# A change to a kernel

A Trainium2 kernel in raw Bass. Each change is traced through the code before it is run; then its result is given, and at the end why.

## The inputs

From the reference program:

~~~python
kernel_name = 'mk_recurrent_d1_jaxref_r8_b737e2'
~~~

The reference program's inputs, by name, type and shape:

~~~text
L0_attn_x: float32 [4, 1024, 256]
L0_attn_Wq: float32 [256, 256]
L0_attn_Wk: float32 [256, 256]
L0_attn_Wv: float32 [256, 256]
L0_attn_Wu: float32 [256, 256]
L0_attn_Wo: float32 [256, 256]
L0_ffn_gate_w: float32 [16, 256]
L0_ffn_sgate_w: float32 [1, 256]
L0_ffn_w13: float32 [16, 352, 256]
L0_ffn_w2: float32 [16, 256, 176]
L0_ffn_shared_gate_up_w: float32 [1408, 256]
L0_ffn_shared_down_w: float32 [256, 704]
~~~

## The kernel

This version passes the check below. Parts that the changes do not touch are left out, as marked.

~~~python
from contextlib import ExitStack
import concourse.bass as bass
from concourse import mybir
ALU = mybir.AluOpType
ACT = mybir.ActivationFunctionType
AX = mybir.AxisListType
F32 = mybir.dt.float32
R32 = mybir.dt.float32r
I32 = mybir.dt.int32
P = 128
HALF = P // 2
H = 256
KC = H // P
T = 256
S = T // P
HEAD = 16
E = 16
I = 176
SHARED = 4
NE = E + SHARED
IR = I - P
EPS = 1e-5
TOPK = 4
NONE = -3.0e38
MAGIC = float(0x5F3759DF)
CK, CV, CU, CG, CQ = 0, 256, 512, 768, 786
NG = CQ - CG
# ... lines 28 to 30 left out
NW = CD + 2 * H
NTOKENS = 4096
MAXTILE = NTOKENS * TOPK // T + E
NTILE = MAXTILE + 4
KI, KM, KL, KE, KR = 0, P, 2 * P, 3 * P, 3 * P + E
NCONST = KR + NTILE
def build(nc, x, wproj, wo, wffn, consts, out):
    NT = out.shape[0] // P
    NU = NT // S
    NB = 4
    UB = NU // NB
    TB = UB * S
    CAP = NU * T + T
    with ExitStack() as top:
        def psum(name, ctx):
            return ctx.enter_context(nc.psum_tensor(name, [P, 512], F32))
        def sem(name, ctx):
            return ctx.enter_context(nc.semaphore(name))
        def sb(name, shape, dt, ctx):
            return ctx.enter_context(nc.sbuf_tensor(name, shape, dt))
        xg = nc.dram_tensor("xg", (E * CAP, H), F32, kind="Internal").ap()
        yg = nc.dram_tensor("yg", (MAXTILE * T, H), F32, kind="Internal").ap()
        xnd = nc.dram_tensor("xnd", (NU * T, H), F32, kind="Internal").ap()
        xT_hi = sb("xT_hi", [P, KC, NU * T], R32, top)
        xT_lo = sb("xT_lo", [P, KC, NU * T], R32, top)
        s_sb = sb("s_sb", [P, NT, H], F32, top)
        ident = sb("ident", [P, P], F32, top)
        route = {
# ... lines 59 to 64 left out
            "first": sb("first", [P, E + 1], I32, top),
# ... lines 66 to 69 left out
        attention(nc, sb, psum, sem, x_v, wproj, wo, consts, xnd, xg, xT_hi, xT_lo, s_sb, route, ident, NT, NB, UB, TB, CAP)
        with ExitStack() as mid:
            wsh_hi = sb("wsh_hi", [P, SHARED, NW], R32, mid)
            wsh_lo = sb("wsh_lo", [P, SHARED, NW], R32, mid)
            routed_experts(nc, sb, psum, sem, wffn, consts, xg, yg, route, wsh_hi, wsh_lo, ident, CAP)
            shared_and_finish(nc, sb, psum, sem, wsh_hi, wsh_lo, x_v, yg, xT_hi, xT_lo, s_sb, route, out_v, NT, NU)
# ... lines 76 to 84 left out
def attention(nc, sb, psum, sem, x_v, wproj, wo, consts, xnd, xg, xT_hi, xT_lo, s_sb, route, ident, NT, NB, UB, TB, CAP):
    DEAL = 16 * TOPK * TB
    with ExitStack() as ctx:
# ... lines 88 to 121 left out
        at = sb("at", [P, 2, H], F32, ctx)
# ... lines 123 to 131 left out
        before = sb("before", [P, TB + 1, E], F32, ctx)
# ... lines 133 to 186 left out
        with nc.Block() as block:
# ... lines 188 to 281 left out
            def _(dve):
# ... lines 283 to 321 left out
                with dve.Fori(0, NB) as b:
# ... lines 323 to 352 left out
                    dve.sem_inc(dve_passed, 1)
# ... lines 354 to 372 left out
                    dve.sem_inc(dve_passed, 1)
# ... lines 374 to 376 left out
                    dve.sem_inc(rows_ready, 1)
                    for t in range(TB):
# ... lines 379 to 381 left out
                        nc.vector.tensor_tensor(u_sb[:, t, :], psKV[t % 2][:, 0:H], u_sb[:, t, :], ALU.mult).then_inc(p_done, 1)
# ... lines 383 to 386 left out
                    def split_a(t):
                        dve.wait_ge(ah_ready, b * TB + t + 1)
                        nc.vector.tensor_tensor(aT_lo[:, t % 2].rearrange("p k t -> p (k t)"), psT[t % 2][:, 0:H],
                                                f32(aT_hi[:, t % 2].rearrange("p k t -> p (k t)")),
                                                ALU.subtract).then_inc(as_ready, 1)
                    for t in range(TB):
                        if t >= 2:
                            dve.wait_ge(aT_ps, b * TB + t - 1)
                        nc.vector.tensor_tensor(
# ... lines 396 to 398 left out
                            ALU.mult).then_inc(at_ready, 1)
# ... lines 400 to 405 left out
                nc.vector.tensor_copy(route["count_i"][:, :], before[:, 0, :]).then_inc(counts_ready, 1)
            @block.tensor
            def _(pe):
                def transpose_x(p):
                    for k in range(KC):
                        for s in range(S):
                            last = nc.tensor.transpose(psX[:, k * T + s * P:k * T + (s + 1) * P],
                                                       xn[:, p, s, k * P:(k + 1) * P], ident[:, :])
                    last.then_inc(xT_ps, 1)
                def products(out, lhs, rhs):
                    i = 0
                    for k in range(len(lhs)):
                        (ah, al), (bh, bl) = lhs[k], rhs[k]
                        for a, c in ((ah, bh), (ah, bl), (al, bh)):
                            last = nc.tensor.matmul(out, a, c, start=i == 0, stop=i == 3 * len(lhs) - 1)
# ... lines 421 to 428 left out
                with pe.Fori(0, NB) as b:
                    for u in range(UB):
# ... lines 431 to 442 left out
                        for s in range(S):
                            for k in range(KC):
# ... lines 445 to 449 left out
                                last = nc.tensor.matmul(psUG[s][:, 0:H + NG], xl, wh, start=False, stop=k == KC - 1)
                            last.then_inc(ug_ps, 1)
                        for c in range(KC):
                            last = products(psQ[:, c * T:(c + 1) * T], [wcols(k, CQ + c * P, P) for k in range(KC)],
                                            [xcols(k, 0, T) for k in range(KC)])
                        last.then_inc(q_ps, 1)
                        pe.wait_ge(kvl_ready, n * S + S)
                        for s in range(S):
                            for c in range(KC):
                                kk = slice(c * P, (c + 1) * P)
                                for i, (a, v) in enumerate(((k_hi, v_hi), (k_hi, v_lo), (k_lo, v_hi))):
                                    last = nc.tensor.matmul(psA[c][:, 0:P], a[:, s, kk], v[:, s, kk],
                                                            start=u == 0 and s == 0 and i == 0,
                                                            stop=u == UB - 1 and s == S - 1 and i == 2)
                    last.then_inc(kva_ps, 1)
# ... lines 465 to 470 left out
                    for t in range(TB):
                        if t >= 2:
                            pe.wait_ge(p_done, b * TB + t - 1)
                        for c in range(KC):
                            last = products(psKV[t % 2][:, c * P:(c + 1) * P],
                                            [(q_hi[:, c, t * P:(t + 1) * P], q_lo[:, c, t * P:(t + 1) * P])],
                                            [(kv_hi[:, c], kv_lo[:, c])])
                        last.then_inc(o_ps, 1)
# ... lines 479 to 484 left out
                    for t in range(TB):
                        pe.wait_ge(at_ready, b * TB + t + 1)
                        for k in range(KC):
                            last = nc.tensor.transpose(psT[t % 2][:, k * P:(k + 1) * P], at[:, t % 2, k * P:(k + 1) * P],
                                                       ident[:, :])
                        last.then_inc(aT_ps, 1)
                        if t:
                            head_out(t - 1)
                    head_out(TB - 1)
# ... lines 494 to 565 stand in the diff
    start = consts_sb[:, :]
    link(nc.vector.tensor_scalar(tile_i[:, :], route["count"][:, :], T - 1.0, None, ALU.add))
    link(nc.vector.tensor_scalar(tile_i[:, :], tile_i[:, :], T.bit_length() - 1, None, ALU.logical_shift_right))
    link(nc.vector.tensor_scalar(tiles[:, :], tile_i[:, :], 1.0, None, ALU.max))
# ... lines 570 to 572 left out
    link(nc.vector.tensor_copy(route["first"][:, :], firstf[:, :]))
# ... lines 574 to 582 left out
def split_weights(nc, pool, raw, w_hi, w_lo, own, n, done):
    nc.gpsimd.tensor_copy(w_hi, raw).then_inc(own, 1)
    pool.wait_ge(own, n)
    nc.gpsimd.tensor_tensor(w_lo[:, 0:CD + H], raw[:, 0:CD + H], f32(w_hi[:, 0:CD + H]), ALU.subtract)
    nc.gpsimd.tensor_tensor(w_lo[0:HALF, CD + H:NW], raw[0:HALF, CD + H:NW], f32(w_hi[0:HALF, CD + H:NW]),
                            ALU.subtract).then_inc(done, 1)
def routed_experts(nc, sb, psum, sem, wffn, consts, xg, yg, route, wsh_hi, wsh_lo, ident, CAP):
    with ExitStack() as ctx:
        RING = 4
        w_raw = sb("w_raw", [P, 2, NW], F32, ctx)
        w_hi = sb("w_hi", [P, 2, NW], R32, ctx)
        w_lo = sb("w_lo", [P, 2, NW], R32, ctx)
        ring = sb("ring", [P, RING, S, H], F32, ctx)
        rows = sb("rows", [P, S, H], F32, ctx)
        x_hi = sb("x_hi", [P, KC, 2 * T], R32, ctx)
        x_lo = sb("x_lo", [P, KC, 2 * T], R32, ctx)
        y = sb("y", [P, 2, S * H], F32, ctx)
        zero = sb("e_zero", [P, S, H], F32, ctx)
        start = sb("start", [P, NTILE], F32, ctx)
        ebase = sb("e_ebase", [P, E], F32, ctx)
        tmp = {"tile_i": sb("tile_i", [P, E], I32, ctx), "tiles": sb("tiles", [P, E], F32, ctx),
# ... lines 604 to 610 stand in the diff
        tables = sem("e_tables", ctx)
# ... lines 612 to 617 stand in the diff
        xT_ps = sem("e_xT_ps", ctx)
        xh_ready = sem("e_xh_ready", ctx)
        xs_ready = sem("e_xs_ready", ctx)
        y_ready = sem("e_y_ready", ctx)
        stored = sem("e_stored", ctx)
        cleared = sem("e_cleared", ctx)
        own = sem("e_dve_own", ctx)
        passed = {k: sem(f"e_passed_{k}", ctx) for k in ("dve", "act", "pool", "sp")}
# ... lines 626 to 640 left out
        with nc.Block() as block:
            @block.sync
            def _(sp):
                sp.sem_inc(stored, 32)
                sp.dma_start(start[:, :], consts[:, KR:KR + NTILE]).then_inc(s_c, 16)
                sp.dma_start(ebase[:, :], consts[:, KE:KE + E]).then_inc(s_c, 16)
                sp.wait_ge(tables, 1)
                def load(g, slot):
                    row = sp.value_load(route["tile_row"][0:1, bass.ds(g, 1)], min_val=0, max_val=E * CAP - T)
                    sp.dma_start(ring[:, slot], xg[bass.ds(row, T), :].rearrange("(s p) h -> p s h", p=P)).then_inc(landed, 16)
# ... lines 651 to 653 left out
                tiles = sp.value_load(route["first"][0:1, E:E + 1], min_val=1, max_val=NTILE - 4)
                with sp.Fori(0, tiles) as g:
                    sp.sem_inc(cleared, 16)
                    sp.wait_ge(copied, g + 1)
                    sp.sem_inc(passed["sp"], 1)
# ... lines 659 to 671 stand in the diff
                sp.wait_ge(cleared, MAXTILE * 16)
                sp.wait_ge(stored, tiles * 16 + 32)
                sp.sem_inc(passed["sp"], 1)
            @block.gpsimd
            def _(pool):
                for p in range(2):
                    pool.dma_start(w_raw[:, p], wffn[p]).then_inc(w_in[p], 16)
# ... lines 679 to 708 stand in the diff
                act.wait_ge(tables, 1)
                def high_x(g):
                    act.wait_ge(xT_ps, g + 1)
                    act.sem_inc(passed["act"], 1)
                    nc.scalar.copy(x_hi[:, :, bass.ds((g % 2) * T, T)],
                                   psX[:, :].rearrange("p (k t) -> p k t", k=KC)).then_inc(xh_ready, 1)
                def result(g):
                    act.wait_ge(ffn.down_ps, g + 2)
                    act.wait_ge(stored, g * 16 + 16)
# ... lines 718 to 729 stand in the diff
                over_experts(expert)(act)
                expert(E - 1, 1, False)
                tiles = act.value_load(route["first"][0:1, E:E + 1], min_val=1, max_val=NTILE - 4)
                result(tiles - 1)
            @block.vector
            def _(dve):
                n_own = [0]
                def link(ins):
                    ins.then_inc(own, 1)
                    n_own[0] += 1
                    dve.wait_ge(own, n_own[0])
                dve.wait_ge(s_c, 32)
                nc.vector.memset(zero[:, :, :], 0.0)
                tile_tables(nc, dve, link, start, route, tmp).then_inc(tables, 1)
                dve.wait_ge(tables, 1)
                link(nc.vector.tensor_tensor(route["shift"][:, :], tmp["firstf"][:, 0:E], ebase[:, :], ALU.subtract))
                ffn.start_vector(nc)
                nc.vector.sem_inc(y_ready, 1)
# ... lines 748 to 754 stand in the diff
                    dve.wait_ge(xh_ready, g + 1)
# ... lines 756 to 767 stand in the diff
                over_experts(expert)(dve)
                expert(E - 1, 1, False)
            @block.tensor
            def _(pe):
                ffn.start_tensor(pe)
                pe.wait_ge(tables, 1)
                def transpose(g):
                    pe.wait_ge(copied, g + 1)
                    for k in range(KC):
                        for s in range(S):
# ... lines 778 to 801 stand in the diff
                tiles = pe.value_load(route["first"][0:1, E:E + 1], min_val=1, max_val=NTILE - 4)
                down(tiles - 1, 1)
def shared_and_finish(nc, sb, psum, sem, wsh_hi, wsh_lo, x_v, yg, xT_hi, xT_lo, s_sb, route, out_v, NT, NU):
    with ExitStack() as ctx:
# ... lines 806 to 809 left out
        gate = sb("gate", [P, NT], F32, ctx)
        weight = sb("weight", [P, TOPK, NT], F32, ctx)
        row4 = sb("row4", [P, NT, TOPK], I32, ctx)
        row_u = sb("row_u", [P, 2, S * TOPK], I32, ctx)
        ye = sb("ye", [P, 2, S, TOPK, H], F32, ctx)
        xf = sb("xf", [P, 2, S, H], F32, ctx)
# ... lines 816 to 823 stand in the diff
        w4_ready = sem("s_w4_ready", ctx)
        x_in = [sem(f"s_x_in{i}", ctx) for i in range(2)]
        y_out = [sem(f"s_y_out{i}", ctx) for i in range(2)]
        ye_in = [sem(f"s_ye_in{i}", ctx) for i in range(2)]
        rows_set = sem("s_rows_set", ctx)
        taken = sem("s_taken", ctx)
        f_ready = sem("s_f_ready", ctx)
        fg_ready = sem("s_fg_ready", ctx)
        yo_ready = sem("s_yo_ready", ctx)
        own = sem("s_dve_own", ctx)
        passed = {k: sem(f"s_passed_{k}", ctx) for k in ("dve", "act", "pool")}
        GATHER = 16 * S * TOPK
        with nc.Block() as block:
            @block.sync
            def _(sp):
                for p in range(2):
                    sp.sem_inc(y_out[p], 16)
                    sp.dma_start(xf[:, p], x_v[p]).then_inc(x_in[p], 16)
                with sp.Fori(0, NU // 2) as n2:
                    for p in range(2):
                        n = n2 * 2 + p
                        sp.wait_ge(yo_ready, n + 3)
                        sp.dma_start(out_v[bass.ds(n, 1)].rearrange("o p s h -> p (o s) h"), yo[:, p]).then_inc(y_out[p], 16)
                        sp.dma_start(xf[:, p], x_v[bass.ds(n + 2, 1)].rearrange("o p s h -> p (o s) h")).then_inc(x_in[p], 16)
                for p in range(2):
                    sp.wait_ge(y_out[p], 16 * (NU // 2) + 16)
                    sp.wait_ge(x_in[p], 16 * (NU // 2 + 1))
            @block.gpsimd
            def _(pool):
                pool.wait_ge(row4_ready, 1)
                with pool.Fori(0, NU // 2) as n2:
                    for p in range(2):
                        n = n2 * 2 + p
                        pool.wait_ge(f_ready, n + 1)
                        pool.sem_inc(passed["pool"], 1)
                        nc.gpsimd.tensor_copy(row_u[:, p].rearrange("p (s k) -> p s k", s=S),
                                              row4[:, bass.ds(n * S, S), :]).then_inc(rows_set, 1)
                        pool.wait_ge(rows_set, n + 1)
                        pool.sem_inc(passed["pool"], 1)
                        for s in range(S):
                            for k in range(TOPK):
# ... lines 865 to 868 left out
                                ).then_inc(ye_in[p], 16)
            @block.scalar
            def _(act):
                act.wait_ge(shifted, 1)
                nc.scalar.activation(ex[:, :, :], ex[:, :, :], ACT.Exp)
                nc.scalar.activation(gate[:, :], route["logit"][:, :, 0], ACT.Tanh, scale=0.5).then_inc(ex_ready, 1)
                act.preload_act_table(ACT.Silu)
# ... lines 876 to 893 stand in the diff
                n_own = [0]
                def link(ins):
                    ins.then_inc(own, 1)
# ... lines 897 to 903 stand in the diff
                for k in range(TOPK):
                    link(nc.vector.tensor_tensor(pick[:, :, :], route["slot"][:, :, :],
                                                 route["slot4"][:, :, k].unsqueeze(2).broadcast_to([P, NT, E]), ALU.is_equal))
                    link(nc.vector.tensor_tensor(pick[:, :, :], pick[:, :, :],
                                                 route["shift"][:, :].unsqueeze(1).broadcast_to([P, NT, E]), ALU.mult))
                    link(nc.vector.tensor_reduce(lmax[:, :], pick[:, :, :], AX.X, ALU.add))
                    last = nc.vector.tensor_tensor(row4[:, :, k], route["slot4"][:, :, k], lmax[:, :], ALU.add)
                    link(last)
                nc.vector.sem_inc(row4_ready, 1)
                link(nc.vector.tensor_reduce(lmax[:, :], logits, AX.X, ALU.max))
                nc.vector.tensor_tensor(ex[:, :, :], logits, lmax[:, :].unsqueeze(2).broadcast_to([P, NT, E]),
                                        ALU.subtract).then_inc(shifted, 1)
# ... lines 916 to 918 left out
                link(nc.vector.tensor_tensor(ex[:, :, :], ex[:, :, :], den[:, :].unsqueeze(2).broadcast_to([P, NT, E]), ALU.mult))
                for k in range(TOPK):
                    link(nc.vector.tensor_tensor(pick[:, :, :], route["slot"][:, :, :],
                                                 route["slot4"][:, :, k].unsqueeze(2).broadcast_to([P, NT, E]), ALU.is_equal))
                    link(nc.vector.tensor_tensor(pick[:, :, :], pick[:, :, :], ex[:, :, :], ALU.mult))
# ... lines 924 to 957 stand in the diff
                    dve.wait_ge(y_out[p], m_in)
                    nc.vector.tensor_tensor(yo[:, p], fg[:, :, :], xf[:, p], ALU.add).then_inc(yo_ready, 1)
                for j in range(SHARED):
                    step(0, j)
# ... lines 962 to 972 stand in the diff
                with dve.Fori(0, NU // 2 - 1) as m2:
# ... lines 974 to 1005 stand in the diff
    from concourse.bass_utils import run_bass_kernel_spmd
    a = {k: np.asarray(v) for k, v in inputs.items()}
    x = a["L0_attn_x"]
# ... lines 1009 to 1018 left out
    gu = np.concatenate([a["L0_ffn_w13"].reshape(E, 2, I, H), sgu], 0)
    dn = np.concatenate([a["L0_ffn_w2"], a["L0_ffn_shared_down_w"].reshape(H, SHARED, I).transpose(1, 0, 2)], 0)
    guT = gu.transpose(0, 3, 1, 2)
    pad = zeros(NE, H, P // 2 - IR)
    up = np.concatenate([guT[:, :, 0, :P], guT[:, :, 0, P:], pad, guT[:, :, 1, P:], pad, guT[:, :, 1, :P]], 2)
# ... lines 1024 to 1030 stand in the diff
        np.eye(P), (head[:, None] == head[None, :]) / float(HEAD), np.triu(np.ones((P, P)), 1),
        np.tile(1.0 + np.arange(E) * (NTOK + T), (P, 1)),
        np.tile(np.arange(NTILE) * float(T), (P, 1))], 1).astype(np.float32)
    xp = np.concatenate([x.reshape(B * L, H), zeros(2 * T, H)], 0)
# ... lines 1035 to 1041 left out
~~~

## The check

Each version is built for the chip and then run in the instruction-level simulator with its race detector on. The run must end, and the outputs must be finite and agree with the reference within bounds. A version can fail by a data race, a semaphore race, a deadlock, NaN or inf, wrong values, a read of memory that it has not written, or a refusal by the build. The simulator fills memory that was never written with NaN and refuses most reads of bytes that still belong to an earlier tile.

## Change 1, to the kernel above

~~~diff
--- before.py
+++ after.py
@@ -494,72 +494,88 @@
 def f32(ap):
     return ap.bitcast(F32)
 class Ffn:
-    def __init__(self, tag, sb, psum, sem, ctx):
+    def __init__(self, tag, sb, psum, sem, ctx, split):
+        self.split = split
         self.sg0 = sb(tag + "sg0", [P, T], F32, ctx)
         self.sgm = sb(tag + "sgm", [P, T], F32, ctx)
         self.h0 = sb(tag + "h0", [P, T], F32, ctx)
         self.hm = sb(tag + "hm", [P, T], F32, ctx)
-        self.h0_hi = sb(tag + "h0_hi", [P, T], R32, ctx)
-        self.h0_lo = sb(tag + "h0_lo", [P, T], R32, ctx)
-        self.hm_s = sb(tag + "hm_s", [P, T], R32, ctx)
+        self.h0_hi = sb(tag + "h0_hi", [P, split * T], R32, ctx)
+        self.h0_lo = sb(tag + "h0_lo", [P, split * T], R32, ctx)
+        self.hm_s = sb(tag + "hm_s", [P, split * T], R32, ctx)
+        self.psM = psum(tag + "psM", ctx)
         self.psG = psum(tag + "psG", ctx)
-        self.psM = psum(tag + "psM", ctx)
         self.psU = psum(tag + "psU", ctx)
         self.up_ps = sem(tag + "up_ps", ctx)
         self.sg_ready = sem(tag + "sg_ready", ctx)
-        self.h_done = sem(tag + "h_done", ctx)
+        self.hm_made = sem(tag + "hm_made", ctx)
+        self.h0_made = sem(tag + "h0_made", ctx)
         self.hh_ready = sem(tag + "hh_ready", ctx)
         self.hl_ready = sem(tag + "hl_ready", ctx)
         self.down_ps = sem(tag + "down_ps", ctx)
+    @staticmethod
+    def half(r):
+        return slice(r * T, (r + 1) * T) if isinstance(r, int) else bass.ds(r * T, T)
     def start_vector(self, nc):
-        nc.vector.sem_inc(self.h_done, 1)
-        nc.vector.sem_inc(self.hl_ready, 1)
+        nc.vector.sem_inc(self.hm_made, 2)
+        nc.vector.sem_inc(self.h0_made, 2)
+        nc.vector.sem_inc(self.hl_ready, 2)
     def start_tensor(self, pe):
-        pe.sem_inc(self.down_ps, 1)
-    def up(self, nc, pe, q, w_hi, w_lo, x_hi, x_lo, between=None):
-        pe.wait_ge(self.h_done, q + 1)
-        for c, bank in enumerate((self.psG, self.psM, self.psU)):
+        pe.sem_inc(self.down_ps, self.split)
+    def up(self, nc, pe, q, r, w_hi, w_lo, x_hi, x_lo, between=lambda c: None):
+        for c, bank in ((1, self.psM), (0, self.psG), (2, self.psU)):
+            pe.wait_ge(self.hm_made if c == 1 else self.h0_made, q + 1)
             i = 0
             for k in range(KC):
                 cols = slice(k * NUP + c * P, k * NUP + (c + 1) * P)
                 for w, xx in ((w_hi, x_hi), (w_hi, x_lo), (w_lo, x_hi)):
-                    last = nc.tensor.matmul(bank[:, 0:T], w[:, cols], xx(k), start=i == 0, stop=i == 5)
+                    last = nc.tensor.matmul(bank[:, self.half(r)], w[:, cols], xx(k), start=i == 0, stop=i == 5)
                     i += 1
             last.then_inc(self.up_ps, 1)
-            if c == 0 and between:
-                between()
-    def down(self, nc, pe, q, w_hi, w_lo, out, first=True, last_of_sum=True):
-        pe.wait_ge(self.hl_ready, q + 2)
+            between(c)
+    def down(self, nc, pe, q, b, w_hi, w_lo, out, first=True, last_of_sum=True):
+        pe.wait_ge(self.hl_ready, q * 2 + 4)
         d0, d1 = slice(CD, CD + H), slice(CD + H, NW)
-        ops = ((self.h0_hi, w_hi, d0), (self.h0_hi, w_lo, d0), (self.h0_lo, w_hi, d0),
-               (self.hm_s, w_hi, d1), (self.hm_s, w_lo, d1))
+        ops = ((self.hm_s, w_hi, d1), (self.hm_s, w_lo, d1),
+               (self.h0_hi, w_hi, d0), (self.h0_hi, w_lo, d0), (self.h0_lo, w_hi, d0))
         for s in range(S):
             for i, (h, w, d) in enumerate(ops):
-                last = nc.tensor.matmul(out[s], h[:, s * P:(s + 1) * P], w[:, d], start=first and i == 0,
+                at = slice(b * T + s * P, b * T + (s + 1) * P)
+                last = nc.tensor.matmul(out[s], h[:, at], w[:, d], start=first and i == 0,
                                         stop=last_of_sum and i == len(ops) - 1)
         last.then_inc(self.down_ps, 1)
-    def gate0(self, nc, act, q):
+    def gate_rest(self, nc, act, q, r):
         act.wait_ge(self.up_ps, q * 3 + 1)
-        nc.scalar.activation(self.sg0[:, :], self.psG[:, 0:T], ACT.Silu).then_inc(self.sg_ready, 1)
-    def gate_rest(self, nc, act, q):
+        act.wait_ge(self.hm_made, q + 2)
+        nc.scalar.activation(self.sgm[0:HALF, :], self.psM[0:HALF, self.half(r)], ACT.Silu).then_inc(self.sg_ready, 1)
+    def high_rest(self, nc, act, q, b):
+        act.wait_ge(self.hm_made, q + 3)
+        act.wait_ge(self.down_ps, q + 1)
+        nc.scalar.copy(self.hm_s[0:HALF, self.half(b)], self.hm[0:HALF, :]).then_inc(self.hh_ready, 1)
+    def gate0(self, nc, act, q, r):
         act.wait_ge(self.up_ps, q * 3 + 2)
-        nc.scalar.activation(self.sgm[0:HALF, :], self.psM[0:HALF, 0:T], ACT.Silu).then_inc(self.sg_ready, 1)
-    def high(self, nc, act, q):
-        act.wait_ge(self.h_done, q + 2)
-        act.wait_ge(self.down_ps, q + 1)
-        nc.scalar.copy(self.h0_hi[:, :], self.h0[:, :])
-        nc.scalar.copy(self.hm_s[0:HALF, :], self.hm[0:HALF, :]).then_inc(self.hh_ready, 1)
-    def hidden(self, nc, dve, q):
+        act.wait_ge(self.h0_made, q + 2)
+        nc.scalar.activation(self.sg0[:, :], self.psG[:, self.half(r)], ACT.Silu).then_inc(self.sg_ready, 1)
+    def high0(self, nc, act, q, b):
+        act.wait_ge(self.h0_made, q + 3)
+        nc.scalar.copy(self.h0_hi[:, self.half(b)], self.h0[:, :]).then_inc(self.hh_ready, 1)
+    def hidden_rest(self, nc, dve, q, r):
+        dve.wait_ge(self.sg_ready, q * 2 + 1)
+        dve.wait_ge(self.hl_ready, q * 2 + 1)
+        nc.vector.tensor_tensor(self.hm[0:HALF, :], self.psM[HALF:P, self.half(r)], self.sgm[0:HALF, :],
+                                ALU.mult).then_inc(self.hm_made, 1)
+    def low_rest(self, nc, dve, q, b):
+        dve.wait_ge(self.hh_ready, q * 2 + 1)
+        nc.vector.tensor_tensor(self.hm_s[HALF:P, self.half(b)], self.hm[0:HALF, :], f32(self.hm_s[0:HALF, self.half(b)]),
+                                ALU.subtract).then_inc(self.hl_ready, 1)
+    def hidden0(self, nc, dve, q, r):
         dve.wait_ge(self.up_ps, q * 3 + 3)
         dve.wait_ge(self.sg_ready, q * 2 + 2)
-        dve.wait_ge(self.hl_ready, q + 1)
-        nc.vector.tensor_tensor(self.h0[:, :], self.psU[:, 0:T], self.sg0[:, :], ALU.mult)
-        nc.vector.tensor_tensor(self.hm[0:HALF, :], self.psM[HALF:P, 0:T], self.sgm[0:HALF, :],
-                                ALU.mult).then_inc(self.h_done, 1)
-    def low(self, nc, dve, q):
-        dve.wait_ge(self.hh_ready, q + 1)
-        nc.vector.tensor_tensor(self.h0_lo[:, :], self.h0[:, :], f32(self.h0_hi[:, :]), ALU.subtract)
-        nc.vector.tensor_tensor(self.hm_s[HALF:P, :], self.hm[0:HALF, :], f32(self.hm_s[0:HALF, :]),
+        dve.wait_ge(self.hl_ready, q * 2 + 2)
+        nc.vector.tensor_tensor(self.h0[:, :], self.psU[:, self.half(r)], self.sg0[:, :], ALU.mult).then_inc(self.h0_made, 1)
+    def low0(self, nc, dve, q, b):
+        dve.wait_ge(self.hh_ready, q * 2 + 2)
+        nc.vector.tensor_tensor(self.h0_lo[:, self.half(b)], self.h0[:, :], f32(self.h0_hi[:, self.half(b)]),
                                 ALU.subtract).then_inc(self.hl_ready, 1)
 def tile_tables(nc, dve, link, consts_sb, route, tmp):
     tile_i, tiles, firstf, step, cmp, row = (tmp[k] for k in ("tile_i", "tiles", "firstf", "step", "cmp", "row"))
@@ -604,7 +620,7 @@
                "firstf": sb("firstf", [P, E + 1], F32, ctx), "step": sb("step", [P, E], F32, ctx),
                "cmp": ring[:, :, :, :].rearrange("p r s h -> p (r s h)")[:, 0:NTILE * E].rearrange("p (g e) -> p g e", e=E),
                "row": sb("row", [P, NTILE], F32, ctx), "cap": CAP}
-        ffn = Ffn("e_", sb, psum, sem, ctx)
+        ffn = Ffn("e_", sb, psum, sem, ctx, 1)
         psX = psum("e_psX", ctx)
         psD = psum("e_psD", ctx)
         s_c = sem("e_consts", ctx)
@@ -612,6 +628,7 @@
         w_in = [sem(f"e_w_in{i}", ctx) for i in range(2)]
         zeroed = sem("e_zeroed", ctx)
         wh_done = sem("e_wh_done", ctx)
+        w_split = sem("e_w_split", ctx)
         w_ready = sem("e_w_ready", ctx)
         landed = sem("e_landed", ctx)
         copied = sem("e_copied", ctx)
@@ -659,13 +676,14 @@
                     row = sp.value_load(route["tile_row"][0:1, bass.ds(g + RING, 1)], min_val=0, max_val=E * CAP - T)
                     sp.dma_start(ring[:, bass.ds(g % RING, 1)].rearrange("p o s h -> p (o s) h"),
                                  xg[bass.ds(row, T), :].rearrange("(s p) h -> p s h", p=P)).then_inc(landed, 16)
+                    sp.wait_ge(y_ready, g + 2)
+                    sp.sem_inc(passed["sp"], 1)
+                    sp.dma_start(yg[bass.ds(g * T, T), :].rearrange("(s p) h -> p s h", p=P),
+                                 y[:, bass.ds(g % 2, 1)].rearrange("p o (s h) -> p (o s) h", s=S)).then_inc(stored, 16)
                     sp.wait_ge(landed, g * 16 + 16 * (RING + 1))
                     sp.sem_inc(passed["sp"], 1)
-                    sp.wait_ge(y_ready, g + 2)
+                    sp.wait_ge(stored, g * 16 + 48)
                     sp.sem_inc(passed["sp"], 1)
-                    sp.wait_ge(stored, g * 16 + 32)
-                    sp.dma_start(yg[bass.ds(g * T, T), :].rearrange("(s p) h -> p s h", p=P),
-                                 y[:, bass.ds(g % 2, 1)].rearrange("p o (s h) -> p (o s) h", s=S)).then_inc(stored, 16)
                 with sp.If(tiles < MAXTILE):
                     with sp.Fori(tiles, MAXTILE) as g:
                         sp.dma_start(yg[bass.ds(g * T, T), :].rearrange("(s p) h -> p s h", p=P), zero[:, :, :]).then_inc(cleared, 16)
@@ -679,30 +697,39 @@
                 nc.gpsimd.memset(f32(wsh_lo[HALF:P, :, CD + H:NW]), 0.0)
                 nc.gpsimd.memset(f32(w_lo[HALF:P, :, CD + H:NW]), 0.0).then_inc(zeroed, 1)
                 pool.wait_ge(zeroed, 1)
+                def split_next(i, p, i_in, hi, lo):
+                    pool.wait_ge(w_in[p], i_in)
+                    if not isinstance(i, int):
+                        pool.sem_inc(passed["pool"], 1)
+                    split_weights(nc, pool, w_raw[:, p], hi, lo, wh_done, i + 1, w_split)
+                    pool.wait_ge(w_split, i + 1)
+                    if not isinstance(i, int):
+                        pool.sem_inc(passed["pool"], 1)
+                        pool.dma_start(w_raw[:, p], wffn[bass.ds(i + 2, 1)].rearrange("o p n -> p (o n)")).then_inc(w_in[p], 16)
+                    elif i + 2 < NE:
+                        pool.dma_start(w_raw[:, p], wffn[i + 2]).then_inc(w_in[p], 16)
+                def routed(e, q, i, p, i_in):
+                    g = pool.value_load(route["first"][0:1, bass.ds(e - 1, 1)], min_val=1, max_val=NTILE - 4)
+                    pool.wait_ge(ffn.down_ps, g + 1)
+                    pool.sem_inc(passed["pool"], 1)
+                    split_next(i, p, i_in, w_hi[:, q], w_lo[:, q])
+                    pool.sem_inc(w_ready, 1)
                 for e in range(2):
-                    pool.wait_ge(w_in[e], 16)
-                    split_weights(nc, pool, w_raw[:, e], w_hi[:, e], w_lo[:, e], wh_done, e + 1, w_ready)
-                    pool.wait_ge(w_ready, e + 1)
-                    pool.dma_start(w_raw[:, e], wffn[e + 2]).then_inc(w_in[e], 16)
+                    split_next(e, e, 16, w_hi[:, e], w_lo[:, e])
+                    pool.sem_inc(w_ready, 1)
                 pool.wait_ge(tables, 1)
-                with pool.Fori(1, E // 2) as j:
-                    for p in range(2):
-                        e = j * 2 + p
-                        g = pool.value_load(route["first"][0:1, bass.ds(e - 1, 1)], min_val=1, max_val=NTILE - 4)
-                        pool.wait_ge(ffn.down_ps, g + 1)
-                        pool.wait_ge(w_in[p], j * 16 + 16)
-                        pool.sem_inc(passed["pool"], 1)
-                        split_weights(nc, pool, w_raw[:, p], w_hi[:, p], w_lo[:, p], wh_done, e + 1, w_ready)
-                        pool.wait_ge(w_ready, e + 1)
-                        pool.sem_inc(passed["pool"], 1)
-                        pool.dma_start(w_raw[:, p], wffn[bass.ds(e + 2, 1)].rearrange("o p n -> p (o n)")).then_inc(w_in[p], 16)
-                for j in range(SHARED):
-                    p = j % 2
-                    pool.wait_ge(w_in[p], 16 * (E // 2 + j // 2 + 1))
-                    split_weights(nc, pool, w_raw[:, p], wsh_hi[:, j], wsh_lo[:, j], wh_done, E + j + 1, w_ready)
-                    if j < 2:
-                        pool.wait_ge(w_ready, E + j + 1)
-                        pool.dma_start(w_raw[:, p], wffn[E + j + 2]).then_inc(w_in[p], 16)
+                with pool.Fori(0, SHARED // 2) as j:
+                    for q in range(2):
+                        i = j * 4 + (2 + 2 * q)
+                        routed(j * 2 + (2 + q), q, i, 0, j * 32 + 16 * (q + 2))
+                        split_next(i + 1, 1, j * 32 + 16 * (q + 2), wsh_hi[:, bass.ds(j * 2 + q, 1)].rearrange("p o n -> p (o n)"),
+                                   wsh_lo[:, bass.ds(j * 2 + q, 1)].rearrange("p o n -> p (o n)"))
+                E0 = 2 + SHARED
+                with pool.Fori(0, (E - E0) // 2 - 1) as j:
+                    for q in range(2):
+                        routed(j * 2 + (E0 + q), q, j * 2 + (E0 + SHARED + q), q, j * 16 + 16 * (2 + SHARED))
+                for q in range(2):
+                    routed(E - 2 + q, q, NE - 2 + q, q, 16 * NE // 2)
             @block.scalar
             def _(act):
                 act.preload_act_table(ACT.Silu)
@@ -718,12 +745,14 @@
                     act.sem_inc(passed["act"], 1)
                     nc.scalar.copy(y[:, bass.ds(g % 2, 1), :].rearrange("p o n -> p (o n)"), psD[:, :]).then_inc(y_ready, 1)
                 def tile(g, before=True):
-                    ffn.gate0(nc, act, g)
+                    r = g % 2
+                    ffn.gate_rest(nc, act, g, r)
                     high_x(g + 1)
-                    ffn.gate_rest(nc, act, g)
-                    ffn.high(nc, act, g)
+                    ffn.gate0(nc, act, g, r)
+                    ffn.high_rest(nc, act, g, 0)
                     if before:
                         result(g - 1)
+                    ffn.high0(nc, act, g, 0)
                 high_x(0)
                 def expert(e, p, first):
                     expert_tiles(act, e, lambda g: tile(g, not first), tile)
@@ -748,7 +777,8 @@
                 def copy_rows(g):
                     dve.wait_ge(landed, g * 16 + 16)
                     dve.wait_ge(xT_ps, g)
-                    dve.sem_inc(passed["dve"], 1)
+                    if not isinstance(g, int):
+                        dve.sem_inc(passed["dve"], 1)
                     nc.vector.tensor_copy(rows[:, :, :], ring[:, bass.ds(g % RING, 1)].rearrange("p o s h -> p (o s) h")).then_inc(copied, 1)
                 def low_x(g):
                     cols = bass.ds((g % 2) * T, T)
@@ -756,12 +786,16 @@
                     nc.vector.tensor_tensor(x_lo[:, :, cols], psX[:, :].rearrange("p (k t) -> p k t", k=KC),
                                             f32(x_hi[:, :, cols]), ALU.subtract).then_inc(xs_ready, 1)
                 def tile(g):
-                    copy_rows(g + 1)
+                    r = g % 2
+                    ffn.hidden_rest(nc, dve, g, r)
                     low_x(g + 1)
-                    ffn.hidden(nc, dve, g)
-                    ffn.low(nc, dve, g)
+                    ffn.low_rest(nc, dve, g, 0)
+                    ffn.hidden0(nc, dve, g, r)
+                    ffn.low0(nc, dve, g, 0)
+                    copy_rows(g + 2)
                 dve.wait_ge(landed, 16)
                 nc.vector.tensor_copy(rows[:, :, :], ring[:, 0]).then_inc(copied, 1)
+                copy_rows(1)
                 low_x(0)
                 def expert(e, p, first):
                     expert_tiles(dve, e, tile, tile)
@@ -778,24 +812,26 @@
                             last = nc.tensor.transpose(psX[:, k * T + s * P:k * T + (s + 1) * P],
                                                        rows[:, s, k * P:(k + 1) * P], ident[:, :])
                     last.then_inc(xT_ps, 1)
-                def up(g, p):
+                def up(g, p, down_before=None):
                     pe.wait_ge(xs_ready, g + 1)
                     cols = bass.ds((g % 2) * T, T)
-                    ffn.up(nc, pe, g, w_hi[:, p], w_lo[:, p], lambda k: x_hi[:, k, cols], lambda k: x_lo[:, k, cols],
-                           between=lambda: transpose(g + 1))
+                    def between(c):
+                        if c == 1:
+                            transpose(g + 1)
+                        if c == 0 and down_before is not None:
+                            down(g - 1, down_before)
+                    ffn.up(nc, pe, g, g % 2, w_hi[:, p], w_lo[:, p], lambda k: x_hi[:, k, cols], lambda k: x_lo[:, k, cols],
+                           between)
                 def down(g, p):
                     pe.wait_ge(y_ready, g + 1)
-                    ffn.down(nc, pe, g, w_hi[:, p], w_lo[:, p], [psD[:, s * H:(s + 1) * H] for s in range(S)])
+                    ffn.down(nc, pe, g, 0, w_hi[:, p], w_lo[:, p], [psD[:, s * H:(s + 1) * H] for s in range(S)])
                 transpose(0)
                 def expert(e, p, first):
                     def first_tile(g):
                         pe.wait_ge(w_ready, e + 1)
-                        up(g, p)
-                        if not first:
-                            down(g - 1, 1 - p)
+                        up(g, p, None if first else 1 - p)
                     def next_tile(g):
-                        up(g, p)
-                        down(g - 1, p)
+                        up(g, p, p)
                     expert_tiles(pe, e, first_tile, next_tile)
                 over_experts(expert)(pe)
                 expert(E - 1, 1, False)
@@ -816,8 +852,8 @@
         f = sb("f", [P, S, H], F32, ctx)
         fg = sb("fg", [P, S, H], F32, ctx)
         yo = sb("yo", [P, 2, S, H], F32, ctx)
-        ffn = Ffn("s_", sb, psum, sem, ctx)
-        psD = [psum(f"s_psD{s}", ctx) for s in range(S)]
+        ffn = Ffn("s_", sb, psum, sem, ctx, 2)
+        psD = [psum(f"s_psD{d}", ctx) for d in range(2)]
         row4_ready = sem("s_row4_ready", ctx)
         shifted = sem("s_shifted", ctx)
         ex_ready = sem("s_ex_ready", ctx)
@@ -876,18 +912,33 @@
                 def gated(n):
                     act.wait_ge(f_ready, n + 3)
                     act.wait_ge(yo_ready, n + 2)
+                    act.sem_inc(passed["act"], 1)
                     nc.scalar.activation(fg[:, :, :], f[:, :, :], ACT.Silu).then_inc(fg_ready, 1)
-                def unit(n, before):
+                def take(m, d):
+                    act.wait_ge(ffn.down_ps, m * SHARED + SHARED + 2)
+                    act.wait_ge(fg_ready, m + 1)
+                    act.wait_ge(f_ready, m + 2)
+                    act.sem_inc(passed["act"], 1)
+                    for s in range(S):
+                        nc.scalar.activation(f[:, s, :], psD[d][:, s * H:(s + 1) * H], ACT.Copy,
+                                             scale=gate[:, bass.ds(m * S + s, 1)]).then_inc(taken, 1)
+                def unit(n, d, before):
                     for j in range(SHARED):
                         q = n * SHARED + j
-                        ffn.gate0(nc, act, q)
-                        ffn.gate_rest(nc, act, q)
                         if before and j == SHARED - 1:
                             gated(n - 1)
-                        ffn.high(nc, act, q)
-                unit(0, False)
-                with act.Fori(1, NU) as n:
-                    unit(n, True)
+                        ffn.gate_rest(nc, act, q, j % 2)
+                        ffn.high_rest(nc, act, q, j % 2)
+                        ffn.gate0(nc, act, q, j % 2)
+                        ffn.high0(nc, act, q, j % 2)
+                        if before and j == 0:
+                            take(n - 1, 1 - d)
+                unit(0, 0, False)
+                unit(1, 1, True)
+                with act.Fori(1, NU // 2) as n2:
+                    for d in range(2):
+                        unit(n2 * 2 + d, d, True)
+                take(NU - 1, 1)
                 gated(NU - 1)
             @block.vector
             def _(dve):
@@ -897,7 +948,8 @@
                     n_own[0] += 1
                     dve.wait_ge(own, n_own[0])
                 ffn.start_vector(nc)
-                nc.vector.sem_inc(taken, 1)
+                nc.vector.sem_inc(taken, 2)
+                nc.vector.sem_inc(fg_ready, 1)
                 nc.vector.sem_inc(f_ready, 2)
                 nc.vector.sem_inc(yo_ready, 2)
                 logits = route["logit"][:, :, 1:1 + E]
@@ -924,34 +976,32 @@
                     link(nc.vector.tensor_reduce(weight[:, k, :], pick[:, :, :], AX.X, ALU.add))
                 link(nc.vector.tensor_scalar(gate[:, :], gate[:, :], 0.5, 0.5, ALU.mult, ALU.add))
                 OWN0 = n_own[0]
-                PER_UNIT = S * (TOPK + 1)
+                PER_UNIT = S * TOPK
                 def scalar_of(ap, t):
                     return ap[:, bass.ds(t, 1)]
                 def step(n, j):
-                    ffn.hidden(nc, dve, n * SHARED + j)
-                    ffn.low(nc, dve, n * SHARED + j)
-                def own_wait(m, k):
-                    dve.wait_ge(own, m * PER_UNIT + (OWN0 + k))
-                def take(m):
-                    dve.wait_ge(ffn.down_ps, m * SHARED + SHARED + 1)
-                    dve.wait_ge(fg_ready, m) if not isinstance(m, int) or m > 0 else None
-                    for s in range(S):
-                        nc.vector.tensor_scalar(f[:, s, :], psD[s][:, 0:H], scalar_of(gate, m * S + s), None,
-                                                ALU.mult).then_inc(own, 1)
-                    own_wait(m, 2)
-                    dve.sem_inc(taken, 1)
-                def add_experts(m, p, s, m_in):
-                    dve.wait_ge(ye_in[p], m_in)
-                    for k in range(TOPK):
-                        last = nc.vector.scalar_tensor_tensor(out=f[:, s, :], in0=ye[:, p, s, k, :],
-                                                              scalar=scalar_of(weight[:, k, :], m * S + s),
-                                                              in1=f[:, s, :], op0=ALU.mult, op1=ALU.add)
-                        last.then_inc(own, 1)
-                        own_wait(m, 2 + s * TOPK + k + 1)
-                    if s == S - 1:
+                    q, r = n * SHARED + j, j % 2
+                    ffn.hidden_rest(nc, dve, q, r)
+                    ffn.low_rest(nc, dve, q, r)
+                    ffn.hidden0(nc, dve, q, r)
+                    ffn.low0(nc, dve, q, r)
+                def add_experts(m, p, ks, m_in):
+                    if ks[0] == 0:
+                        dve.wait_ge(ye_in[p], m_in)
+                    for k in ks:
+                        for s in range(S):
+                            if k == 0:
+                                dve.wait_ge(taken, m * S + s + 3)
+                            else:
+                                dve.wait_ge(own, m * PER_UNIT + (OWN0 + (k - 1) * S + s + 1))
+                            nc.vector.scalar_tensor_tensor(out=f[:, s, :], in0=ye[:, p, s, k, :],
+                                                           scalar=scalar_of(weight[:, k, :], m * S + s),
+                                                           in1=f[:, s, :], op0=ALU.mult, op1=ALU.add).then_inc(own, 1)
+                    if ks[-1] == TOPK - 1:
+                        dve.wait_ge(own, m * PER_UNIT + (OWN0 + PER_UNIT))
                         dve.sem_inc(f_ready, 1)
                 def finish(m, p, m_in):
-                    dve.wait_ge(fg_ready, m + 1)
+                    dve.wait_ge(fg_ready, m + 2)
                     nc.vector.tensor_tensor(fg[:, :, :], fg[:, :, :], s_sb[:, bass.ds(m * S, S), :], ALU.mult).then_inc(passed["dve"], 1)
                     dve.wait_ge(passed["dve"], m + 1)
                     dve.wait_ge(x_in[p], m_in)
@@ -962,11 +1012,10 @@
                 def unit(n, m2, p):
                     m = n - 1
                     step(n, 0)
-                    take(m)
                     step(n, 1)
-                    add_experts(m, p, 0, m2 * GATHER + GATHER)
+                    add_experts(m, p, (0, 1), m2 * GATHER + GATHER)
                     step(n, 2)
-                    add_experts(m, p, 1, m2 * GATHER + GATHER)
+                    add_experts(m, p, (2, 3), m2 * GATHER + GATHER)
                     step(n, 3)
                     finish(m, p, m2 * 16 + 16)
                 unit(1, 0, 0)
@@ -974,32 +1023,37 @@
                     unit(m2 * 2 + 2, m2, 1)
                     unit(m2 * 2 + 3, m2 + 1, 0)
                 m = NU - 1
-                take(m)
-                for s in range(S):
-                    add_experts(m, 1, s, (m // 2) * GATHER + GATHER)
+                add_experts(m, 1, range(TOPK), (m // 2) * GATHER + GATHER)
                 finish(m, 1, (m // 2) * 16 + 16)
             @block.tensor
             def _(pe):
                 ffn.start_tensor(pe)
                 def up(n, j):
                     cols = bass.ds(n * T, T)
-                    ffn.up(nc, pe, n * SHARED + j, wsh_hi[:, j], wsh_lo[:, j], lambda k: xT_hi[:, k, cols], lambda k: xT_lo[:, k, cols])
-                def down(n, j):
+                    ffn.up(nc, pe, n * SHARED + j, j % 2, wsh_hi[:, j], wsh_lo[:, j],
+                           lambda k: xT_hi[:, k, cols], lambda k: xT_lo[:, k, cols])
+                def down(n, d, j):
                     if j == 0:
-                        pe.wait_ge(taken, n + 1)
-                    ffn.down(nc, pe, n * SHARED + j, wsh_hi[:, j], wsh_lo[:, j], [psD[s][:, 0:H] for s in range(S)],
-                             first=j == 0, last_of_sum=j == SHARED - 1)
-                up(0, 0)
-                with pe.Fori(0, NU - 1) as n:
+                        pe.wait_ge(taken, max(2, n * S - S + 2) if isinstance(n, int) else n * S - S + 2)
+                    ffn.down(nc, pe, n * SHARED + j, j % 2, wsh_hi[:, j], wsh_lo[:, j],
+                             [psD[d][:, s * H:(s + 1) * H] for s in range(S)], first=j == 0, last_of_sum=j == SHARED - 1)
+                def unit(n, d):
                     for j in range(1, SHARED):
                         up(n, j)
-                        down(n, j - 1)
+                        down(n, d, j - 1)
                     up(n + 1, 0)
-                    down(n, SHARED - 1)
+                    down(n, d, SHARED - 1)
+                up(0, 0)
+                unit(0, 0)
+                unit(1, 1)
+                with pe.Fori(1, NU // 2 - 1) as n2:
+                    for d in range(2):
+                        unit(n2 * 2 + d, d)
+                unit(NU - 2, 0)
                 for j in range(1, SHARED):
                     up(NU - 1, j)
-                    down(NU - 1, j - 1)
-                down(NU - 1, SHARED - 1)
+                    down(NU - 1, 1, j - 1)
+                down(NU - 1, 1, SHARED - 1)
 def kernel(**inputs):
     import numpy as np
     import concourse.bacc as bacc
@@ -1024,7 +1078,9 @@
     up = up.reshape(NE, KC, P, NUP).transpose(0, 2, 1, 3).reshape(NE, P, CD)
     dT = dn.transpose(0, 2, 1)
     rest = np.concatenate([dT[:, P:], zeros(NE, P // 2 - IR, H)], 1)
-    wffn = np.ascontiguousarray(np.concatenate([up, dT[:, :P], np.concatenate([rest, rest], 1)], 2))
+    wffn = np.concatenate([up, dT[:, :P], np.concatenate([rest, rest], 1)], 2)
+    order = [0, 1] + [i for j in range(SHARED) for i in (2 + j, E + j)] + list(range(2 + SHARED, E))
+    wffn = np.ascontiguousarray(wffn[order])
     head = np.arange(P) // HEAD
     NTOK = B * L
     consts = np.concatenate([
~~~

### Trace

1. Hunks in order.
- `Ffn`: `h0_hi`, `h0_lo`, `hm_s` become `split * T` wide; `psM`, `psG`, `psU` are used in two 256-column halves; `h_done` splits into `hm_made` and `h0_made`; `hl_ready` counts two per step.
- `routed_experts`: `split=1`; new `w_split`.
- sync: the `yg` store moves before the `landed` wait, and the `stored` wait follows the store.
- gpsimd: weight splitting is reordered, with shared weights interleaved.
- scalar, vector, tensor of the routed part: new tile order, `copy_rows` two ahead, `down` inside `up`.
- Shared part: `split=2`; `psD` is indexed by unit parity `d` instead of row half `s`; `take` moves to scalar; `taken`, `fg_ready`, `own` are recounted; `add_experts` goes by `k`.
- Host: `wffn` reordered by `order`.

2. Weight order. `order` is 0, 1, 2, 16, 3, 17, 4, 18, 5, 19, 6..15. Pool at j=0, q=0: i=2, expert 2, slot 0; then i=3, shared 0. At q=1: i=4, expert 3, then i=5, shared 1. At j=1: i=6, 7, 8, 9. Then E0=6: i=10 is expert 6. The last loop trip is j=3, q=1, i=17, expert 13, and it loads i+2=19. The tail takes i=18, 19 as experts 14, 15. Waits on `w_in`: i=2 needs 32, i=4 needs 48, i=10 needs 96, i=18 needs 160; each equals 16*(i//2+1). Every index meets its row.

3. Does `w_ready` still count experts? It rises after each `w_split` wait of a routed expert only, so `w_ready >= e + 1` means expert e is split. The shared splits raise `w_split` but not `w_ready`, and the block's end precedes their readers.

4. Routed banks. Could the PE write half 1 of `psM` while half 0 of the same bank is read? up(g+1) waits `xs_ready >= g + 2`, raised by `low_x(g+1)`, which stands behind `hidden_rest(g)` on the vector FIFO; `hidden_rest(g)` itself follows the Silu of `psM`. For `psG`, the PE passes transpose(g+2) first, which needs `copied >= g + 3`. That comes from `copy_rows(g + 2)`, last in tile(g), after `hidden0(g)` has waited `sg_ready >= 2g+2`. So `psG` and `psU` of g+1 also come after the readers of g.

5. Routed `psD`. Both row halves share one bank, but each `down` has `first=True, last_of_sum=True`: s=0 finishes all five products before the s=1 start clears the bank's bits. No s=0 product follows, and data are not cleared. The value stands.

6. Single-buffered hidden operands, `split=1`. `high_rest(g)` waits `down_ps >= g + 1`. The start value is 1, so down(g-1) is done before `hm_s` is rewritten. `high0` follows on the same queue. down(g) waits `hl_ready >= 2g+4`: 2 initial plus two for each of g+1 tiles. PE runs up(g+1) psM, transpose, psG, then down(g), needing tile g's results. No cycle appears.

7. Store order in sync. At g=0: `y_ready >= 2`. One initial increment plus result(0) gives 2. result(g) waits `stored >= 16g+16`, and the initial 32 covers g=0 and 1. The store makes 48, which `stored >= g*16+48` requires. This closes. result(0) runs in ACT tile(1), whose input needs only ring tiles already loaded.

8. Shared scalar and vector counters. `taken` starts at 2 and gains 2 per unit. `add_experts` for m=0 waits 3 for s=0 and 4 for s=1. take(0) waits `down_ps >= 6`: 2 initial plus four downs. `fg_ready` starts at 1; take(0) needs 1, finish(0) needs 2. gated(0) needs `f_ready >= 3`: 2 plus one. `own` at k=1, s=0 waits OWN0+1, raised by k=0, s=0. All reachable.

9. Shared `psD`, now the accumulation over shared experts. The lines are `[psD[d][:, s * H:(s + 1) * H] for s in range(S)], first=j == 0, last_of_sum=j == SHARED - 1`, and inside `down` `for s in range(S)` with `start=first and i == 0`. H=256 fp32, so s=0 takes bytes 0..1023 and s=1 bytes 1024..2047 of one 2 KiB bank. The replaced lines gave each s its own bank. Does the second start damage the first group?
 Unit 0, j=0: s=0, i=0 starts, clearing the bank's bits, then sets those of columns 0..255; four products add. s=1, i=0 then starts. The Trainium skill's PSUM page says such a start clears `has_written` over the whole bank in the written quadrants, so columns 0..255 lose their bits, keeping data. s=1 sets columns 256..511.
 j=1: `start` is False. s=0, i=0 finds its bits clear and overwrites the j=0 sum; i=1..4 add. s=1 finds its bits set and adds properly.
 j=2, 3: both halves add. At the end s=1 holds experts 0..3 and s=0 only 1..3. Each unit repeats this, because j=0 starts again. No line restores the bits or the lost sum.

10. Effect. `take` copies `psD[d][:, s * H:(s + 1) * H]` times `gate` into `f`; the missing contribution of shared chunk 0 in every even 128-row half reaches `fg` and `yo`. The values are finite, and a whole quarter of the shared sum is absent before the gate and Silu.

11. Shared bank ordering. PE up(q+1) writes the other half of `psM` after `hm_made >= q + 2`, that is hidden_rest(q-1); down(q-1) adds `hl_ready >= 2q+2`. Neither orders it after the reads of psM at q. Bytes are disjoint, but the bank and quadrants are the same; the skill's PSUM page counts that as a collision. In time, psG(q), psU(q) and down(q-1), 32 matmuls for `psM`, stand between, so overlap is possible rather than certain. Whether the detector works by bank for unordered accesses is not printed.

12. Weighing. Step 9 is certain on every schedule and, on a chip, yields finite wrong numbers with no error. Step 11 is a possible bank conflict and the main rival. The forecast is wrong values, from the second start in the shared `psD[d]` bank.

Verdict before the run: it gives wrong values (chance of passing: 7 in 100).

### Result

The version failed with a data race.

~~~text
PsumBankConflict: PSUM bank conflict (core 0): Activation READ(s_psM) and the earlier PE WRITE(s_psM) both use PSUM bank 0, partitions 0-31, and nothing orders them: the earlier instruction is PE instruction #3656 and engine Activation is only synchronized with PE instructions through #3638.
Prior Instruction I-5614 :  PE Matmult out=[dt.float32@s_psM_set+256:[[512, 128], [1, 256]]] in=[dt.float32r@xT_hi_set+4096:[[8192, 128], [1, 256]], dt.float32r@wsh_lo_set+1792:[[5120, 128], [1, 128]]] start_tensor_calc=False stop_tensor_calc=True tile_size=(128, 128) tile_position=(0, 0)  update:S[s_up_ps]++1
Current Instruction I-4616 : ACT Activation wait:S[s_hm_made]>=2 out=[dt.float32@s_sgm_set:[[256, 64], [1, 256]]] in=[dt.float32@s_psM_set:[[512, 64], [1, 256]], 0, 1, 0] func=ActivationFunctionType.Silu  update:S[s_sg_ready]++1
~~~

## Trying a fix

Step 11 found it: PE #3656 ends expert 1's `psM` product at +256, 18 matmuls past #3638, unordered with step 0's Silu (`s_hm_made` >= 2). `psG` and `psU` repeat the slip. Each half needs its own bank; step 9's second start in `psD[d]` must also go.

~~~diff
--- before.py
+++ after.py
@@ -504,7 +504,7 @@
         self.h0_lo = sb(tag + "h0_lo", [P, split * T], R32, ctx)
         self.hm_s = sb(tag + "hm_s", [P, split * T], R32, ctx)
-        self.psM = psum(tag + "psM", ctx)
-        self.psG = psum(tag + "psG", ctx)
-        self.psU = psum(tag + "psU", ctx)
+        self.psM = [psum(tag + f"psM{i}", ctx) for i in range(split)]
+        self.psG = [psum(tag + f"psG{i}", ctx) for i in range(split)]
+        self.psU = [psum(tag + f"psU{i}", ctx) for i in range(split)]
         self.up_ps = sem(tag + "up_ps", ctx)
         self.sg_ready = sem(tag + "sg_ready", ctx)
@@ -517,4 +517,6 @@
     def half(r):
         return slice(r * T, (r + 1) * T) if isinstance(r, int) else bass.ds(r * T, T)
+    def part(self, banks, r, rows=slice(0, P)):
+        return banks[r][rows, 0:T] if self.split == 2 else banks[0][rows, self.half(r)]
     def start_vector(self, nc):
         nc.vector.sem_inc(self.hm_made, 2)
@@ -530,5 +532,5 @@
                 cols = slice(k * NUP + c * P, k * NUP + (c + 1) * P)
                 for w, xx in ((w_hi, x_hi), (w_hi, x_lo), (w_lo, x_hi)):
-                    last = nc.tensor.matmul(bank[:, self.half(r)], w[:, cols], xx(k), start=i == 0, stop=i == 5)
+                    last = nc.tensor.matmul(self.part(bank, r), w[:, cols], xx(k), start=i == 0, stop=i == 5)
                     i += 1
             last.then_inc(self.up_ps, 1)
@@ -542,5 +544,5 @@
             for i, (h, w, d) in enumerate(ops):
                 at = slice(b * T + s * P, b * T + (s + 1) * P)
-                last = nc.tensor.matmul(out[s], h[:, at], w[:, d], start=first and i == 0,
+                last = nc.tensor.matmul(out[s], h[:, at], w[:, d], start=first and s == 0 and i == 0,
                                         stop=last_of_sum and i == len(ops) - 1)
         last.then_inc(self.down_ps, 1)
@@ -548,5 +550,5 @@
         act.wait_ge(self.up_ps, q * 3 + 1)
         act.wait_ge(self.hm_made, q + 2)
-        nc.scalar.activation(self.sgm[0:HALF, :], self.psM[0:HALF, self.half(r)], ACT.Silu).then_inc(self.sg_ready, 1)
+        nc.scalar.activation(self.sgm[0:HALF, :], self.part(self.psM, r, slice(0, HALF)), ACT.Silu).then_inc(self.sg_ready, 1)
     def high_rest(self, nc, act, q, b):
         act.wait_ge(self.hm_made, q + 3)
@@ -556,5 +558,5 @@
         act.wait_ge(self.up_ps, q * 3 + 2)
         act.wait_ge(self.h0_made, q + 2)
-        nc.scalar.activation(self.sg0[:, :], self.psG[:, self.half(r)], ACT.Silu).then_inc(self.sg_ready, 1)
+        nc.scalar.activation(self.sg0[:, :], self.part(self.psG, r), ACT.Silu).then_inc(self.sg_ready, 1)
     def high0(self, nc, act, q, b):
         act.wait_ge(self.h0_made, q + 3)
@@ -563,5 +565,5 @@
         dve.wait_ge(self.sg_ready, q * 2 + 1)
         dve.wait_ge(self.hl_ready, q * 2 + 1)
-        nc.vector.tensor_tensor(self.hm[0:HALF, :], self.psM[HALF:P, self.half(r)], self.sgm[0:HALF, :],
+        nc.vector.tensor_tensor(self.hm[0:HALF, :], self.part(self.psM, r, slice(HALF, P)), self.sgm[0:HALF, :],
                                 ALU.mult).then_inc(self.hm_made, 1)
     def low_rest(self, nc, dve, q, b):
@@ -573,5 +575,5 @@
         dve.wait_ge(self.sg_ready, q * 2 + 2)
         dve.wait_ge(self.hl_ready, q * 2 + 2)
-        nc.vector.tensor_tensor(self.h0[:, :], self.psU[:, self.half(r)], self.sg0[:, :], ALU.mult).then_inc(self.h0_made, 1)
+        nc.vector.tensor_tensor(self.h0[:, :], self.part(self.psU, r), self.sg0[:, :], ALU.mult).then_inc(self.h0_made, 1)
     def low0(self, nc, dve, q, b):
         dve.wait_ge(self.hh_ready, q * 2 + 2)
~~~

A shared bank is now rewritten only two steps later, and `hm_made` or `h0_made` >= q + 1 already covers its readers of q-2. One start per `psD[d]` lets s=1 overwrite cleared bits and keeps the s=0 sum. The shared part then uses six banks plus two, exactly eight, which likely fits because no other allocation there is printed. The routed part keeps its banks. The main risk is a fault later in the shared part that this one hid. Chance of passing: 84 in 100.

The patched version stopped with an error in the simulator.

~~~text
RuntimeError: I-3851: start=False matmul into e_psD outside an open accumulation group in that PSUM bank (none started, already stopped, or the data belongs to another group): missing start=True?
~~~

### A second try, on top of the first

The first try's patch fell short. Its edit to the start flag reached the routed part too: in `e_psD` the s=0 group stops on its fifth product, and s=1 then came with start=False, which I-3851 reports as outside an open group. The run stopped in the routed part, so the shared banks were not yet tested. Step 9 needs the s=0 and s=1 sums, which run interleaved over four experts, to be separate groups, each with its own start and stop. That takes a bank per half and parity, four for `psD`, with the original start flag restored. Two for `psM` and one each for `psG` and `psU` make eight. The shared `psG` and `psU` halves then need a wait for the other half's readers: hidden0(q-1) done means `h0_made` >= q + 2, while the routed part keeps q + 1.

~~~diff
--- before.py
+++ after.py
@@ -505,6 +505,6 @@
         self.hm_s = sb(tag + "hm_s", [P, split * T], R32, ctx)
         self.psM = [psum(tag + f"psM{i}", ctx) for i in range(split)]
-        self.psG = [psum(tag + f"psG{i}", ctx) for i in range(split)]
-        self.psU = [psum(tag + f"psU{i}", ctx) for i in range(split)]
+        self.psG = [psum(tag + "psG", ctx)]
+        self.psU = [psum(tag + "psU", ctx)]
         self.up_ps = sem(tag + "up_ps", ctx)
         self.sg_ready = sem(tag + "sg_ready", ctx)
@@ -518,5 +518,5 @@
         return slice(r * T, (r + 1) * T) if isinstance(r, int) else bass.ds(r * T, T)
     def part(self, banks, r, rows=slice(0, P)):
-        return banks[r][rows, 0:T] if self.split == 2 else banks[0][rows, self.half(r)]
+        return banks[r][rows, 0:T] if len(banks) == 2 else banks[0][rows, self.half(r)]
     def start_vector(self, nc):
         nc.vector.sem_inc(self.hm_made, 2)
@@ -527,5 +527,5 @@
     def up(self, nc, pe, q, r, w_hi, w_lo, x_hi, x_lo, between=lambda c: None):
         for c, bank in ((1, self.psM), (0, self.psG), (2, self.psU)):
-            pe.wait_ge(self.hm_made if c == 1 else self.h0_made, q + 1)
+            pe.wait_ge(self.hm_made if c == 1 else self.h0_made, q + (1 if c == 1 else self.split))
             i = 0
             for k in range(KC):
@@ -544,5 +544,5 @@
             for i, (h, w, d) in enumerate(ops):
                 at = slice(b * T + s * P, b * T + (s + 1) * P)
-                last = nc.tensor.matmul(out[s], h[:, at], w[:, d], start=first and s == 0 and i == 0,
+                last = nc.tensor.matmul(out[s], h[:, at], w[:, d], start=first and i == 0,
                                         stop=last_of_sum and i == len(ops) - 1)
         last.then_inc(self.down_ps, 1)
@@ -856,5 +856,5 @@
         yo = sb("yo", [P, 2, S, H], F32, ctx)
         ffn = Ffn("s_", sb, psum, sem, ctx, 2)
-        psD = [psum(f"s_psD{d}", ctx) for d in range(2)]
+        psD = [[psum(f"s_psD{d}{s}", ctx) for s in range(S)] for d in range(2)]
         row4_ready = sem("s_row4_ready", ctx)
         shifted = sem("s_shifted", ctx)
@@ -923,5 +923,5 @@
                     act.sem_inc(passed["act"], 1)
                     for s in range(S):
-                        nc.scalar.activation(f[:, s, :], psD[d][:, s * H:(s + 1) * H], ACT.Copy,
+                        nc.scalar.activation(f[:, s, :], psD[d][s][:, 0:H], ACT.Copy,
                                              scale=gate[:, bass.ds(m * S + s, 1)]).then_inc(taken, 1)
                 def unit(n, d, before):
@@ -1039,5 +1039,5 @@
                         pe.wait_ge(taken, max(2, n * S - S + 2) if isinstance(n, int) else n * S - S + 2)
                     ffn.down(nc, pe, n * SHARED + j, j % 2, wsh_hi[:, j], wsh_lo[:, j],
-                             [psD[d][:, s * H:(s + 1) * H] for s in range(S)], first=j == 0, last_of_sum=j == SHARED - 1)
+                             [psD[d][s][:, 0:H] for s in range(S)], first=j == 0, last_of_sum=j == SHARED - 1)
                 def unit(n, d):
                     for j in range(1, SHARED):
~~~

Every accumulation group now owns its bank while it is open, or stops before the next starts there. `psM` of q+1 goes to the other bank; `psG` and `psU` of q+1 wait for hidden0(q), which follows the Silu of q. The new wait asks only for vector work whose `down` and `take` come earlier in the PE and scalar queues, so no cycle shows. Eight banks fit if none is allocated outside. A later shared fault remains the risk. Chance of passing: 88 in 100.

The patched version passed the check.

The pass confirms the order of accesses, the values and the eight-bank total, which rested partly on left-out lines; nothing was run on a chip. The patch cures the fault. The first try's "Each half needs its own bank" is too strong: `psG` and `psU` pass in one bank each with a longer wait. That gives up running them a step ahead in the shared part. The second try's claim that step 9 needs separate groups, and so a bank per half and parity, is also too strong: by the Trainium skill's PSUM page, two sums in disjoint columns may share a bank when only the first matmul issued there starts. Whether the simulator takes that form in the shared part was not run. The `psD` split was not tested alone.

## Why change 1 failed

The deciding rule is the message's and the Trainium skill's PSUM page's: engines must be kept apart by bank and quadrant, whatever the columns. `start_vector` seeds `hm_made` with 2, so `up(1)`, which needs 2, is held by no vector work.

In the original, `h_done >= q + 1`, seeded with 1, held `up(1)` until `hidden(0)` had read.

A chip can be harmed: the page reports an error and wrong reads when such accesses overlap. How often they overlap here was not run.

The first try met a second rule, in the simulator: a matmul of `down` with start=False must find an accumulation group open in that bank. In `e_psD` the s=0 group had just stopped.

The trace in hindsight. Step 11 found the pair but ranked it below step 9: "overlap is possible rather than certain. Whether the detector works by bank for unordered accesses is not printed." The message shows that the detector goes by bank and reports the pair because nothing orders it. The count was wrong: `psG`, `psU` and `down` are 6 + 6 + 10 = 22 matmuls, not 32. At q=0 no `down` precedes `up(1)`, so 12. Putting q=1, for `up(1)`, into `pe.wait_ge(self.hm_made if c == 1 else self.h0_made, q + 1)` with the seed of 2 shows a wait already met.

Step 12 then put step 9 first as certain. Step 9's arithmetic agrees with the PSUM page, but the bank conflict stopped the run first, and its effect was not run. The first try's message suggests that the simulator might refuse step 9's accumulation in one bank before any comparison of values. The patched version lacks the slip, with `psD[d][s][:, 0:H]` in separate banks.

To carry over. When a PSUM buffer is double-buffered as two column halves of one bank, and the producer's semaphore is seeded so that it may run one step ahead, put the first step's numbers into the wait. A write to one half needs an order against another engine's access to the other half in the same quadrants, or its own bank.
